# A change to a kernel

A Trainium2 kernel in raw Bass. Each change is traced through the code before it is run; then its result is given, and at the end why.

## The inputs

From the reference program:

~~~python
kernel_name = 'mk_prb_d2_jaxref_r4_0341c4'
~~~

The reference program's inputs, by name, type and shape:

~~~text
L0_attn_hidden_states: float32 [1, 4096, 256]
L0_attn_c_attn_w: float32 [256, 768]
L0_attn_c_attn_b: float32 [768]
L0_attn_c_proj_w: float32 [256, 256]
L0_attn_c_proj_b: float32 [256]
L0_ffn_kernel: bfloat16 [256, 256]
L0_ffn_input_scale: float32 [1]
L0_ffn_kernel_scale: float32 [1]
L0_ffn_bias: bfloat16 [256]
L1_attn_Wqkv: float32 [256, 768]
L1_attn_Wproj: float32 [256, 256]
L1_ffn_n1_w: float32 [256]
L1_ffn_n2_w: float32 [256]
L1_ffn_wq: float32 [256, 256]
L1_ffn_wk: float32 [256, 256]
L1_ffn_wv: float32 [256, 256]
L1_ffn_wo: float32 [256, 256]
L1_ffn_qn_w: float32 [16]
L1_ffn_kn_w: float32 [16]
L1_ffn_gate_w: float32 [4, 256]
L1_ffn_e0_up: float32 [512, 256]
L1_ffn_e0_down: float32 [256, 512]
L1_ffn_e1_w1: float32 [512, 256]
L1_ffn_e1_w2: float32 [512, 256]
L1_ffn_e1_down: float32 [256, 512]
L1_ffn_e2_l1: float32 [512, 256]
L1_ffn_e2_l2: float32 [512, 512]
L1_ffn_e2_l3: float32 [512, 512]
L1_ffn_e2_l4: float32 [256, 512]
L1_ffn_e3_down: float32 [256, 256]
L1_ffn_e3_up: float32 [512, 256]
L1_ffn_e3_out: float32 [256, 512]
~~~

## The kernel

This version passes the check below. Parts that the changes do not touch are left out, as marked.

~~~python
from contextlib import ExitStack
import numpy as np
import concourse.bass as bass
from concourse import mybir
F32 = mybir.dt.float32
BF16 = mybir.dt.bfloat16
F16 = mybir.dt.float16
U32 = mybir.dt.uint32
F32R = mybir.dt.float32r
ALU = mybir.AluOpType
ACT = mybir.ActivationFunctionType
AX = mybir.AxisListType
P = 128
TOKENS, DIM = 4096, 256
HEADS, HEAD_DIM = 16, 16
STRIP = 512
STRIPS = TOKENS // STRIP
BLOCKS = STRIP // P
DC = DIM // P
GROUP = 4
GROUPS = HEADS // GROUP
GCOL = 32
TERMS = ((0, 0), (0, 1), (1, 0), (1, 1), (0, 2), (2, 0))
TROWS = len(TERMS) * HEAD_DIM
MROWS = 3
SCALE = HEAD_DIM ** -0.5
STRIDE = 8
NSTR = TOKENS // STRIDE
NEG0 = -10000.0 / SCALE
NEG1 = -1e30
LN_EPS = 1e-5
RMS_EPS = 1.1920929e-07
MASKED = 64
KEPT = DIM - MASKED
QK = 2 * DIM
FP8_FIRST_NAN = 480.0
EXPERTS = 4
class Signal:
    def __init__(self, nc, ctx, name):
        self.sem, self.count = ctx.enter_context(nc.semaphore(name)), 0
    def mark(self, instruction, by=1):
        instruction.then_inc(self.sem, by)
        self.count += by
        return (self, self.count)
# ... lines 45 to 48 left out
        for mark in marks:
# ... lines 50 to 55 left out
class Slot:
    def __init__(self, tile, load_signal=None, store_signal=None):
        self.tile, self.load_signal, self.store_signal = tile, load_signal, store_signal
        self.readers, self.ready = [], None
class Ring:
    def __init__(self, slots):
        self.slots, self.at = slots, 0
    def take(self):
        slot = self.slots[self.at % len(self.slots)]
        self.at += 1
        old, slot.readers = slot.readers, []
        return slot, old
# ... lines 68 to 71 left out
def _build(nc, ctx, d, out):
    pe, dve, act, pool, sp = nc.tensor, nc.vector, nc.scalar, nc.gpsimd, nc.sync
    w_pe, w_dve, w_act, w_pool, w_sp = (Waiter(e) for e in (pe, dve, act, pool, sp))
    def signal(name):
        return Signal(nc, ctx, name)
    def sbuf(stack, name, shape, dt=F32):
        return stack.enter_context(nc.sbuf_tensor(name, shape, dt))
# ... lines 79 to 81 left out
        store_signals.extend(slot.store_signal for slot in slots if stores)
# ... lines 83 to 90 left out
    def V(instruction):
        return dve_done.mark(instruction)
    def A(instruction):
        return act_done.mark(instruction)
    def G(instruction):
        return pool_done.mark(instruction)
    def T(instruction):
        return pe_done.mark(instruction)
# ... lines 99 to 101 left out
    parts_d = [[scratch(f"parts_scratch{a}_{s}", (QK, TOKENS), BF16) for s in range(3)] for a in range(3)]
    v_d = [scratch(f"v_scratch{a}", (GROUPS, TOKENS, GROUP * GCOL)) for a in range(3)]
    ao_d = [scratch(f"ao_scratch{a}", (TOKENS, DIM)) for a in range(3)]
    psum = ctx.enter_context(nc.psum_tensor("psum", [P, 8, 512], F32))
    const_in = signal("const_in")
    ident = sbuf(ctx, "ident", [P, P])
# ... lines 108 to 130 left out
    def layer_norm(x, xn, stats, small):
        st, mv = stats
# ... lines 133 to 138 left out
        rs, _ = norm_scale(small, mv[:, :, 1], LN_EPS)
        for b in range(BLOCKS):
            m = V(dve.tensor_scalar(xn[:, b, :], x[:, b, :], mv[:, b, 0:1], rs[:, b:b + 1],
                                    ALU.subtract, ALU.mult))
        return m
    def mean_square(x, junk, ms):
        for b in range(BLOCKS):
            m = V(dve.tensor_tensor_reduce(out=junk[:], in0=x[:, b, :], in1=x[:, b, :], scale=1.0 / DIM,
# ... lines 147 to 176 stand in the diff
                     for i in range(n)])
    def split_weight(stack, staging, name, src, n_in, cols):
        lo_col, hi_col = cols
        shape = [P, n_in // P, hi_col - lo_col]
        high, low = sbuf(stack, f"{name}_high", shape, F32R), sbuf(stack, f"{name}_low", shape, F32R)
        view = src.rearrange("(c p) n -> p c n", p=P)
        for c in range(n_in // P):
            slot, readers = staging.take()
            w_sp(*readers)
            part = slot.tile[:, 0:shape[2]]
            w_dve(slot.load_signal.mark(sp.dma_start(part, view[:, c, lo_col:hi_col]), 16))
            w_dve(V(dve.tensor_copy(high[:, c, :], part)))
            m = V(dve.tensor_tensor(low[:, c, :], part, high[:, c, :].bitcast(F32), ALU.subtract))
            slot.readers.append(m)
        return (high, low), m
    def product(out_ap, left, right, chunks):
        pairs = [(l, r, c) for c in range(chunks) for l, r in ((0, 0), (0, 1), (1, 0))]
        for n, (l, r, c) in enumerate(pairs):
            m = pe.matmul(out_ap, left(l, c), right(r, c), start=(n == 0), stop=(n == len(pairs) - 1))
# ... lines 196 to 229 stand in the diff
            dst = v_d[a][g, strip * STRIP:(strip + 1) * STRIP, :].rearrange("(b p) n -> p b n", p=P)
            kept = ve_slot.store_signal.mark(sp.dma_start(dst, ve_slot.tile[:, :, g * GROUP * GCOL:(g + 1) * GROUP * GCOL]), 16)
        return kept
    def v_columns(ve, b, n=1):
        return ve[:, b:b + n, :].rearrange("p b (h n) -> p b h n", n=GCOL)[:, :, :, 0:HEAD_DIM]
    def everyone_waits():
        last = [(s, s.count) for s in [pe_done, dve_done, act_done, pool_done] + store_signals if s.count]
        for w in (w_pe, w_dve, w_act, w_pool, w_sp):
            w(*last)
    with ExitStack() as st1:
# ... lines 240 to 242 left out
        bqk_t = sbuf(st1, "bqk_t", [P, QK // P])
# ... lines 244 to 254 left out
        for tile, src in ((bqkv[:], d["L0_attn_c_attn_b"].partition_broadcast(P)),
                          (bqk_t[:], d["bias_by_feature"]),
                          (bproj[:], d["L0_attn_c_proj_b"].partition_broadcast(P)),
                          (kraw[:], d["L0_ffn_kernel"].rearrange("(c p) n -> p c n", p=P)),
                          (bias8[:], d["L0_ffn_bias"].partition_broadcast(P)),
                          (scales[:, 0:1], d["L0_ffn_input_scale"].partition_broadcast(P)),
# ... lines 261 to 268 left out
        def round_fp8(src, scale_column, width, out_tile, free):
# ... lines 270 to 274 left out
            m = V(dve.tensor_tensor(a, a, b, ALU.subtract))
            w_act(m)
            w_dve(A(act.activation(c, a, ACT.Square)))
            w_act(V(dve.tensor_scalar(c, c, FP8_FIRST_NAN ** 2, 3e38, ALU.is_ge, ALU.mult)))
            w_dve(A(act.activation(c, c, ACT.Square)), *free)
            return V(dve.scalar_tensor_tensor(out=out_tile, in0=c, scalar=0.0, in1=a, op0=ALU.mult, op1=ALU.add))
        xns = ring(st1, "xn_s", 2, [P, BLOCKS, DIM])
        xts = split_ring(st1, "xt", 2, [P, DC, STRIP])
        xqs = ring(st1, "xq_s", 2, [P, DC, STRIP], BF16)
        qkns = ring(st1, "qkn_s", 2, [P, BLOCKS, QK])
# ... lines 285 to 287 left out
        small = sbuf(st1, "ln_small", [P, 4, BLOCKS])
        parts_ring = Ring([Slot(tuple(sbuf(st1, f"part_{s}", [P, 4, STRIP], BF16) for s in range(3))
                                + (sbuf(st1, "part_rest", [P, 4, STRIP]),), None, signal("parts_stored"))])
        store_signals.extend(slot.store_signal for slot in parts_ring.slots)
# ... lines 292 to 299 stand in the diff
                x_slots.append(load_x(strip + 1))
            x = x_slots[strip]
            xn, xn_free = xns.take()
            w_dve(x.ready, *xn_free)
            state[strip] = dict(x=x, xn=xn, normed=layer_norm(x.tile, xn.tile, stats, small))
# ... lines 305 to 311 stand in the diff
            st = state[strip]
            xq, xq_free = xqs.take()
            w_dve(*state.pop("q8_free"), st["xt_ready"])
            high, low = st["xt"].tile
            m_x = V(dve.tensor_tensor(q8_x[:], high[:].bitcast(F32), low[:].bitcast(F32), ALU.add))
# ... lines 317 to 319 left out
            st["xt"].readers.append(m_x)
            state["q8_free"] = [st["xq_ready"]]
        def qkv(strip):
            st = state[strip]
            high_low = st["xt"].tile
            qkn, qkn_free = qkns.take()
            ve, ve_free = ves.take()
            w_pe(st["xt_ready"], m_w)
            w_act(*qkn_free)
            w_dve(*ve_free)
            for b in range(BLOCKS):
# ... lines 331 to 333 left out
                w_act(T(product(bank.tile, lambda l, c: high_low[l][:, c, tok], lambda r, c: wqkv[r][:, c, 0:QK], DC)))
                m_qk = A(act.activation(qkn.tile[:, b, :], bank.tile, ACT.Copy))
                bank.readers.append(m_qk)
                if b % 2 == 0:
                    vbank, readers = v_banks.take()
                    w_pe(*readers)
                m_mm = T(product(vbank.tile[:, b % 2 * DIM:(b % 2 + 1) * DIM], lambda l, c: high_low[l][:, c, tok],
                                 lambda r, c: wqkv[r][:, c, QK:QK + DIM], DC))
                if b % 2 == 1:
                    w_dve(m_mm)
                    for i in (b - 1, b):
                        m_v = V(dve.tensor_tensor(
                            v_columns(ve.tile, i)[:, 0], vbank.tile[:, i % 2 * DIM:(i % 2 + 1) * DIM].rearrange("p (h n) -> p h n", n=HEAD_DIM),
                            bqkv[:, QK:QK + DIM].rearrange("p (h n) -> p h n", n=HEAD_DIM), ALU.add))
                    vbank.readers.append(m_v)
            st["xt"].readers.append(m_mm)
            ve.readers.append(store_v(0, strip, ve, m_v))
# ... lines 351 to 361 stand in the diff
            st = state[strip]
            x = st["x"]
            w_pe(st["xq_ready"], m_kq)
            w_pool(st["normed"])
            for b in range(BLOCKS):
                based = G(pool.tensor_tensor(x.tile[:, b, :], x.tile[:, b, :], bproj[:], ALU.add))
            for half in range(BLOCKS // 2):
                bank, readers = v_banks.take()
                w_pe(*readers)
                for b in (2 * half, 2 * half + 1):
# ... lines 372 to 374 left out
                m_mm = T(m)
# ... lines 376 to 400 left out
        for strip in range(STRIPS):
            more = strip + 1 < STRIPS
# ... lines 403 to 412 left out
    def attend(jobs, stage):
        groups = [(a, g) for a in jobs for g in range(GROUPS)]
        units = [(a, g, j if n % 2 == 0 else STRIPS - 1 - j) for n, (a, g) in enumerate(groups) for j in range(STRIPS)]
        sparse = jobs == (0,)
        with ExitStack() as st:
            keys = ring(st, f"keys_{stage}_", 2, [TROWS + MROWS, GROUP, TOKENS], BF16, loads=True)
            values = ring(st, f"values_{stage}_", 2, [P, TOKENS // P, GROUP * GCOL], loads=True)
            queries = ring(st, f"queries_{stage}_", 8, [TROWS + MROWS, GROUP, STRIP], BF16, loads=True)
            probs = ring(st, f"probs_{stage}_", 6, [P, 2, STRIP])
            maxes = ring(st, f"maxes_{stage}_", 3, [P, GROUP * BLOCKS, STRIPS])
            neg = sbuf(st, f"neg_{stage}", [P, GROUP * BLOCKS])
            neg_rest = sbuf(st, f"neg_rest_{stage}", [P, GROUP * BLOCKS])
            neg_parts = ring(st, f"neg_parts_{stage}_", 2, [P, 3, GROUP * BLOCKS], BF16)
            neg_rows = ring(st, f"neg_rows_{stage}_", 2, [3 * GROUP * BLOCKS, P], BF16)
            outs = ring(st, f"outs_{stage}_", 2, [P, STRIP])
            recips = ring(st, f"recips_{stage}_", 2, [P, BLOCKS, GROUP])
            aos = ring(st, f"aos_{stage}_", 2, [P, BLOCKS, GROUP * HEAD_DIM], stores=True)
            mask_signal = signal(f"masks_{stage}")
            if sparse:
                str_values = ring(st, "str_values_", 2, [P, NSTR // P, GROUP * GCOL], loads=True)
                mask_q = sbuf(st, "mask_q", [P, P // STRIDE], F16)
                mask_k = sbuf(st, "mask_k", [P, 2 * P * STRIDE - STRIP], F16)
                after_bias = sbuf(st, "after_bias", [P, 1])
                w_act(V(dve.memset(after_bias[:], NEG0 * SCALE)))
                tri0_q = sbuf(st, "tri0_q", [P, STRIP], F16)
# ... lines 438 to 471 stand in the diff
                w_sp(*q_readers)
                for n, (part, _) in enumerate(TERMS):
                    src = parts_d[a][part][g * GROUP * HEAD_DIM:(g + 1) * GROUP * HEAD_DIM, j * STRIP:(j + 1) * STRIP]
                    q.ready = q.load_signal.mark(sp.dma_start(
                        q.tile[n * HEAD_DIM:(n + 1) * HEAD_DIM, :, :],
                        src.rearrange("(h e) t -> e h t", e=HEAD_DIM)), 16)
                unit_state[u] = q
            def max_steps(u):
                a, g, j = u
                steps, now = [], {}
                def begin():
                    now["k"], now["q"] = group_buffers[(a, g)][0], unit_state[u]
# ... lines 484 to 559 left out
                def hand_over():
# ... lines 561 to 564 left out
                    turned = bank.tile.bitcast(BF16)[0:3 * GROUP * BLOCKS, 0:P]
# ... lines 566 to 577 left out
            def attend_steps(u):
                a, g, j = u
                k, v, sv = group_buffers[(a, g)]
# ... lines 581 to 672 left out
                def output():
# ... lines 674 to 676 left out
                    for b in range(BLOCKS):
                        m = pe.transpose(bank.tile[:, b * P:(b + 1) * P], o.tile[:, b * P:(b + 1) * P], ident[:])
                    m = T(m)
                    o.readers.append(m)
                    turned = bank.tile.rearrange("p (b h n) -> p b h n", b=BLOCKS, n=GCOL)
                    r, r_free = recips.take()
                    ao, ao_free = aos.take()
                    w_dve(m, *r_free, *ao_free)
                    w_dve(V(dve.reciprocal(r.tile[:], turned[:, :, :, HEAD_DIM])))
                    m = V(dve.tensor_tensor(
                        ao.tile[:].rearrange("p b (h n) -> p b h n", h=GROUP), turned[:, :, :, 0:HEAD_DIM],
                        r.tile[:].unsqueeze(3).broadcast_to([P, BLOCKS, GROUP, HEAD_DIM]), ALU.mult))
                    bank.readers.append(m)
                    r.readers.append(m)
                    w_sp(m)
                    cols = slice(g * GROUP * HEAD_DIM, (g + 1) * GROUP * HEAD_DIM)
                    ao.readers.append(ao.store_signal.mark(sp.dma_start(rows_of(ao_d[a], j)[:, :, cols], ao.tile[:]), 16))
                steps.append(finish)
# ... lines 695 to 705 stand in the diff
                if n + 1 < len(units):
                    ahead.append((0, None, lambda nxt=units[n + 1]: load_queries(nxt)))
                for i, step in enumerate(u_steps):
                    ahead.append((size[n] / len(u_steps), None, step))
# ... lines 710 to 713 left out
            done_ahead, done, at = 0.0, 0.0, 0
            handed_over = set()
            def run_ahead(goal):
                nonlocal done_ahead, at
                while at < len(ahead) and done_ahead < goal:
                    work, unit, step = ahead[at]
                    step()
                    done_ahead += work
                    handed_over.add(unit)
# ... lines 723 to 729 stand in the diff
                if output:
                    main.insert(9, output)
                output = next_output
# ... lines 733 to 741 stand in the diff
    with ExitStack() as st3:
        weights = signal("middle_weights")
        staging = ring(st3, "stage3_", 2, [P, 3 * DIM], loads=True)
        n1 = sbuf(st3, "n1", [P, DIM])
        qkw = sbuf(st3, "qk_norm_w", [P, 2, HEAD_DIM])
        cos = sbuf(st3, "cos", [P, TOKENS // P, HEAD_DIM])
        sin = sbuf(st3, "sin", [P, TOKENS // P, HEAD_DIM])
        xs = ring(st3, "base_in", 2, [P, BLOCKS, DIM], loads=True, stores=True)
        aos = ring(st3, "ao_in", 2, [P, BLOCKS, DIM], loads=True)
        def load_mid(strip):
            got = []
            for r, src in ((xs, base_d), (aos, ao_d[0])):
                slot, readers = r.take()
                w_sp(*readers)
                slot.ready = slot.load_signal.mark(sp.dma_start(slot.tile[:], rows_of(src, strip)), 16)
                got.append(slot)
            return got
        loaded = [load_mid(0)]
        wproj, m_wproj = split_weight(st3, staging, "wproj0", d["L0_attn_c_proj_w"], DIM, (0, DIM))
        for tile, src in ((n1[:], d["L1_ffn_n1_w"].partition_broadcast(P)),
                          (qkw[:, 0, :], d["L1_ffn_qn_w"].partition_broadcast(P)),
                          (qkw[:, 1, :], d["L1_ffn_kn_w"].partition_broadcast(P)),
                          (cos[:], d["c_cos"]), (sin[:], d["c_sin"])):
            w_in = weights.mark(sp.dma_start(tile, src), 16)
        aots = split_ring(st3, "aot", 1, [P, DC, STRIP])
# ... lines 767 to 769 left out
        qkns = ring(st3, "qkn1_s", 2, [P, BLOCKS, QK])
# ... lines 771 to 775 left out
        rots = ring(st3, "rot", 2, [P, QK])
        turns = ring(st3, "turn", 2, [P, QK])
        hsqs = ring(st3, "head_squares", 2, [P, QK])
        hms = sbuf(st3, "head_ms", [P, BLOCKS, 2 * HEADS])
        hsmall = sbuf(st3, "head_small", [P, 4, BLOCKS * 2 * HEADS])
        parts_ring = Ring([Slot(tuple(sbuf(st3, f"part1_{s}", [P, 4, STRIP], BF16) for s in range(3))
                                + (sbuf(st3, "part1_rest", [P, 4, STRIP]),), None, signal("parts1_stored"))])
# ... lines 783 to 799 stand in the diff
                w_pe(*readers)
                for b in (2 * half, 2 * half + 1):
                    m_mm = T(product(bank.tile[:, b % 2 * DIM:(b % 2 + 1) * DIM],
                                     lambda l, c: aot.tile[l][:, c, b * P:(b + 1) * P], lambda r, c: wproj[r][:, c, :], DC))
                w_dve(m_mm)
                x_half = x.tile[:, 2 * half:2 * half + 2, :]
                m = V(dve.tensor_tensor(x_half, x_half, bank.tile.rearrange("p (b n) -> p b n", b=2), ALU.add))
                bank.readers.append(m)
            aot.readers.append(m_mm)
            w_dve(m)
            w_sp(m)
            x.readers.append(x.store_signal.mark(sp.dma_start(rows_of(x1_d, strip), x.tile[:]), 16))
            xn, xn_free = xns.take()
            w_dve(*xn_free)
            normed = layer_norm(x.tile, xn.tile, stats, small)
            x.readers.append(normed)
            w_sp(normed)
            xn.readers.append(xn.store_signal.mark(sp.dma_start(rows_of(xn_d, strip), xn.tile[:]), 16))
            h, h_free = hs.take()
            w_dve(normed, w_in)
            mean_square(xn.tile, junk, ms)
            rs, _ = norm_scale(small, ms[:], RMS_EPS)
            w_dve(*h_free)
            for b in range(BLOCKS):
# ... lines 824 to 835 stand in the diff
            w_pe(xt_ready)
            w_act(*ve_free, ve.ready)
            for b in range(BLOCKS):
                tok = slice(b * P, (b + 1) * P)
                bank, readers = qk_banks.take()
                w_pe(*readers)
                m = T(product(bank.tile, lambda l, c: xt.tile[l][:, c, tok], lambda r, c: w[r][:, c, 0:QK], DC))
                on_qk(b, bank, m)
                if b % 2 == 0:
                    vbank, readers = v_banks.take()
                    w_pe(*readers)
                m_mm = T(product(vbank.tile[:, b % 2 * DIM:(b % 2 + 1) * DIM], lambda l, c: xt.tile[l][:, c, tok],
                                 lambda r, c: w[r][:, c, QK:QK + DIM], DC))
                if b % 2 == 1:
                    w_act(m_mm)
                    for i in (b - 1, b):
                        m_v = A(act.activation(v_columns(ve.tile, i)[:, 0],
# ... lines 853 to 856 left out
        def rotary(strip):
            st = state[strip]
            qkn, qkn_free = qkns.take()
            w_pool(*qkn_free)
            w_dve(*qkn_free)
            def on_qk(b, bank, m):
                blk = strip * BLOCKS + b
                turn_t, turn_free = turns.take()
                rot_t, rot_free = rots.take()
                w_dve(m, *turn_free, *rot_free)
                q4 = bank.tile.rearrange("p (h n two) -> p h n two", h=2 * HEADS, two=2)
                t4 = turn_t.tile[:].rearrange("p (h n two) -> p h n two", h=2 * HEADS, two=2)
                s4 = sin[:, blk, :].rearrange("p (n two) -> p n two", two=2)
                for two in range(2):
                    V(dve.tensor_tensor(t4[:, :, :, two], q4[:, :, :, 1 - two],
                                        s4[:, :, two].unsqueeze(1).broadcast_to([P, 2 * HEADS, HEAD_DIM // 2]), ALU.mult))
                m = V(dve.tensor_tensor(
                    rot_t.tile[:].rearrange("p (h n) -> p h n", n=HEAD_DIM), bank.tile.rearrange("p (h n) -> p h n", n=HEAD_DIM),
                    cos[:, blk, :].unsqueeze(1).broadcast_to([P, 2 * HEADS, HEAD_DIM]), ALU.mult))
                bank.readers.append(m)
                w_pool(m)
                st["rot_ready"] = G(pool.tensor_tensor(qkn.tile[:, b, :], rot_t.tile[:], turn_t.tile[:], ALU.add))
                turn_t.readers.append(st["rot_ready"])
                rot_t.readers.append(st["rot_ready"])
            ve, m_v = projections(1, st["xt"], st["xt_ready"], wr, on_qk)
# ... lines 882 to 892 stand in the diff
            st = state[strip]
            qkn, qkn_free = qkns.take()
            w_act(*qkn_free)
            def on_qk(b, bank, m):
                w_act(m)
                m = A(act.activation(qkn.tile[:, b, :], bank.tile, ACT.Copy))
                bank.readers.append(m)
                sq, sq_free = hsqs.take()
                w_pool(m, *sq_free)
                m = G(pool.tensor_tensor(sq.tile[:], qkn.tile[:, b, :], qkn.tile[:, b, :], ALU.mult))
                w_dve(m)
                m = V(dve.tensor_reduce(hms[:, b, :], sq.tile[:].rearrange("p (h n) -> p h n", n=HEAD_DIM), AX.X, ALU.add))
                sq.readers.append(m)
# ... lines 906 to 911 stand in the diff
            rs, _ = norm_scale(hsmall, hms_flat, RMS_EPS)
            q3 = qkn.tile[:].rearrange("p b (h n) -> p (b h) n", n=HEAD_DIM)
            m = V(dve.tensor_tensor(q3, q3, rs.unsqueeze(2).broadcast_to([P, BLOCKS * 2 * HEADS, HEAD_DIM]), ALU.mult))
            w_pool(m, w_in)
            for i in range(2):
                q4 = qkn.tile[:, :, i * DIM:(i + 1) * DIM].rearrange("p b (h n) -> p b h n", n=HEAD_DIM)
# ... lines 918 to 924 stand in the diff
        turn(0)
# ... lines 926 to 940 stand in the diff
    with ExitStack() as st5:
        HID = 512
        weights = signal("finish_weights")
        aos = ring(st5, "ao_last_in", 2, [P, BLOCKS, DIM], loads=True)
# ... lines 945 to 951 left out
        def load_end(strip):
            got = []
            for r, src in ((aos, ao_d[2]), (xas, xn_d), (aos, ao_d[1]), (x1s, x1_d)):
                slot, readers = r.take()
                w_sp(*readers)
                slot.ready = slot.load_signal.mark(sp.dma_start(slot.tile[:], rows_of(src, strip)), 16)
                got.append(slot)
            return got
        loaded = {0: load_end(0)}
        for tile, src in ((wo[:], d["L1_ffn_wo"].rearrange("(c p) n -> p c n", p=P)[:, :, MASKED:DIM]),
                          (wp[:], d["L1_attn_Wproj"].rearrange("(c p) n -> p c n", p=P)),
                          (n2[:], d["L1_ffn_n2_w"].partition_broadcast(P)), (lower[:], d["c_lower"])):
            w_in = weights.mark(sp.dma_start(tile, src), 16)
        xfs = ring(st5, "xf", 1, [P, BLOCKS, DIM])
        a_ts = ring(st5, "a_t", 2, [P, DC, STRIP])
        xfts = split_ring(st5, "xft", 1, [P, DC, STRIP])
# ... lines 968 to 972 left out
        logit = sbuf(st5, "logit", [P, BLOCKS, EXPERTS])
        prob = sbuf(st5, "prob", [P, BLOCKS, EXPERTS])
        red = sbuf(st5, "red", [P, BLOCKS, 4])
        beats = sbuf(st5, "beats", [P, BLOCKS, EXPERTS, EXPERTS])
# ... lines 977 to 983 stand in the diff
        w = {}
        def matrix(name, n_in, n_out, first=0):
            w[name], mark = split_weight(st5, staging, name, d["L1_ffn_" + name], n_in, (first, n_out))
            w[name + "_ready"] = mark
        def bcast(ap, n):
            return ap.unsqueeze(2).broadcast_to([P, BLOCKS, n])
# ... lines 990 to 999 stand in the diff
            for half in range(BLOCKS // 2):
                bank, readers = o_banks.take()
                w_pe(*readers)
                for b in (2 * half, 2 * half + 1):
                    for c in range(DC):
                        m = pe.matmul(bank.tile[:, b % 2 * KEPT:(b % 2 + 1) * KEPT], a2t.tile[:, c, b * P:(b + 1) * P],
                                      wo[:, c, :], start=(c == 0), stop=(c == DC - 1))
                m_mm = T(m)
                w_dve(m_mm)
                kept = xa.tile[:, 2 * half:2 * half + 2, MASKED:DIM]
                m = V(dve.tensor_tensor(kept, kept, bank.tile[:, 0:2 * KEPT].rearrange("p (b n) -> p b n", b=2), ALU.add))
                bank.readers.append(m)
            a2t.readers.append(m_mm)
            w_dve(m)
            mean_square(xa.tile, junk, ms)
            rs, _ = norm_scale(small, ms[:], RMS_EPS)
            xf, xf_free = xfs.take()
            w_dve(*xf_free)
            for b in range(BLOCKS):
                normed = V(dve.scalar_tensor_tensor(out=xf.tile[:, b, :], in0=xa.tile[:, b, :], scalar=rs[:, b:b + 1],
                                                    in1=n2[:], op0=ALU.mult, op1=ALU.mult))
            for half in range(BLOCKS // 2):
                bank, readers = o_banks.take()
                w_pe(*readers)
                for b in (2 * half, 2 * half + 1):
                    for c in range(DC):
                        m = pe.matmul(bank.tile[:, b % 2 * DIM:(b % 2 + 1) * DIM], a1t.tile[:, c, b * P:(b + 1) * P],
                                      wp[:, c, :], start=(c == 0), stop=(c == DC - 1))
                m_mm = T(m)
                w_dve(m_mm)
                x_half = x1.tile[:, 2 * half:2 * half + 2, :]
                m = V(dve.tensor_tensor(x_half, x_half, bank.tile.rearrange("p (b n) -> p b n", b=2), ALU.add))
                bank.readers.append(m)
            a1t.readers.append(m_mm)
            w_dve(m)
            m_sum = V(dve.tensor_tensor(xa.tile[:], xa.tile[:], x1.tile[:], ALU.add))
            x1.readers.append(m_sum)
            state[strip] = dict(xa=xa, summed=m_sum, xf=xf, normed=normed)
# ... lines 1038 to 1044 stand in the diff
            xft = st["xft"].tile
            st["wts"], wts_free = wts_ring.take()
            wts = st["wts"].tile
            bank, readers = o_banks.take()
            w_pe(st["xft_ready"], w["gate_w_ready"], *readers)
            for b in range(BLOCKS):
                m = product(bank.tile[:, b * EXPERTS:(b + 1) * EXPERTS], lambda l, c: xft[l][:, c, b * P:(b + 1) * P],
                            lambda r, c: w["gate_w"][r][:, c, :], DC)
            w_dve(T(m), (dve_done, dve_done.count))
# ... lines 1054 to 1059 left out
            m = V(dve.tensor_tensor(logit[:], logit[:], bcast(red[:, :, 0], EXPERTS), ALU.subtract))
            w_act(m)
# ... lines 1062 to 1080 left out
        def hidden(src, src_ready, name, n_in, n_out, func, gate=None):
            slot, free = hids.take()
            high, low = slot.tile
# ... lines 1084 to 1122 left out
        loaded[1] = load_end(1)
# ... lines 1124 to 1126 left out
        for strip in range(STRIPS):
            st = state[strip]
            x_t, x_ready = st["xft"].tile, st["xft_ready"]
            first = strip == 0
# ... lines 1131 to 1186 left out
def shape_constants(bf16):
    part = np.arange(P)[:, None]
    col = np.arange(P)[None, :]
    key_after = (part > col)
    own = np.arange(P // STRIDE)[None, :]
    ahead = np.arange(2 * P * STRIDE - STRIP)[None, :]
    inv = (np.float32(1.0) / np.float32(10000.0) ** (np.arange(0, HEAD_DIM, 2, dtype=np.float32) / np.float32(HEAD_DIM)))
    angle = np.arange(TOKENS, dtype=np.float32)[:, None] * inv.astype(np.float32)[None, :]
    cos = np.repeat(np.cos(angle), 2, axis=-1).astype(np.float32)
    sin = np.repeat(np.sin(angle), 2, axis=-1).astype(np.float32)
    sin[:, 0::2] *= -1
    by_block = lambda t: np.ascontiguousarray(t.reshape(TOKENS // P, P, HEAD_DIM).transpose(1, 0, 2))
    lower = np.tile((np.arange(EXPERTS)[None, :] < np.arange(EXPERTS)[:, None])[None], (P, 1, 1))
    return {
        "c_ident": np.eye(P, dtype=np.float32),
        "c_ident_bf": np.eye(P, dtype=np.float32).astype(bf16),
        "c_ident_h": np.eye(P, dtype=np.float16),
        "c_tri_key": (key_after * np.float32(NEG1)).astype(bf16),
        "c_tri_query": (key_after.T * np.float32(NEG1)).astype(bf16),
        "c_tri0_k": np.tile(key_after * NEG0, (1, BLOCKS)).astype(np.float16),
# ... lines 1207 to 1212 stand in the diff
    import concourse.bacc as _bacc
    from concourse import mybir as _mybir
    from concourse.bass_utils import run_bass_kernel_spmd as _run
    nc = _bacc.Bacc("TRN2", target_bir_lowering=False, num_devices=1)
    host = {"L0_attn_hidden_states": np.asarray(inputs["L0_attn_hidden_states"]).reshape(TOKENS, DIM)}
    for name in _PLAIN:
        host[name] = np.asarray(inputs[name])
    for name in _TRANSPOSED:
        host[name] = np.asarray(inputs[name]).T
    host["bias_by_feature"] = np.asarray(inputs["L0_attn_c_attn_b"])[0:QK].reshape(QK // P, P).T
    host["moe_qkv"] = np.concatenate([np.asarray(inputs["L1_ffn_w" + n]).T for n in "qkv"], axis=1)
    host.update(shape_constants(host["L0_ffn_kernel"].dtype))
    arrays, args = {}, {}
    for name, a in host.items():
        a = np.ascontiguousarray(a)
        arrays[f"in_{name}"] = a
        args[name] = nc.dram_tensor(f"in_{name}", a.shape, _mybir.dt.from_np(a.dtype), kind="ExternalInput").ap()
# ... lines 1230 to 1233 left out
~~~

## The check

Each version is built for the chip and then run in the instruction-level simulator with its race detector on. The run must end, and the outputs must be finite and agree with the reference within bounds. A version can fail by a data race, a semaphore race, a deadlock, NaN or inf, wrong values, a read of memory that it has not written, or a refusal by the build. The simulator fills memory that was never written with NaN and refuses most reads of bytes that still belong to an earlier tile.

## Change 1, to the kernel above

~~~diff
--- before.py
+++ after.py
@@ -147,30 +147,30 @@
                                            scalar=0.0, op0=ALU.mult, op1=ALU.add, accum_out=ms[:, b:b + 1]))
             w_dve(m)
         return m
-    def to_features(x, ready, bank_ring, xt, xt_free):
+    def to_features(x, ready, pairs, xt, xt_free):
+        bank, readers = pairs.take()
+        w_pe(ready, *readers)
         for c in range(DC):
-            bank, readers = bank_ring.take()
-            w_pe(ready, *readers)
             for b in range(BLOCKS):
-                m = pe.transpose(bank.tile[:, b * P:(b + 1) * P], x[:, b, c * P:(c + 1) * P], ident[:])
-            turned = T(m)
-            w_act(turned, *xt_free)
-            m = A(act.activation(xt[:, c, :], bank.tile, ACT.Copy))
-            bank.readers.append(m)
+                m = pe.transpose(bank.tile[:, c, b * P:(b + 1) * P], x[:, b, c * P:(c + 1) * P], ident[:])
+        turned = T(m)
+        w_act(turned, *xt_free)
+        m = A(act.activation(xt[:], bank.tile, ACT.Copy))
+        bank.readers.append(m)
         return m, turned
-    def to_split_features(x, ready, bank_ring, slot, free):
+    def to_split_features(x, ready, pairs, slot, free):
         high, low = slot.tile
+        bank, readers = pairs.take()
+        w_pe(ready, *readers)
         for c in range(DC):
-            bank, readers = bank_ring.take()
-            w_pe(ready, *readers)
             for b in range(BLOCKS):
-                m = pe.transpose(bank.tile[:, b * P:(b + 1) * P], x[:, b, c * P:(c + 1) * P], ident[:])
-            turned = T(m)
-            w_act(turned, *free)
-            m = A(act.activation(high[:, c, :], bank.tile, ACT.Copy))
-            w_dve(m, *free)
-            m = V(dve.tensor_tensor(low[:, c, :], bank.tile, high[:, c, :].bitcast(F32), ALU.subtract))
-            bank.readers.append(m)
+                m = pe.transpose(bank.tile[:, c, b * P:(b + 1) * P], x[:, b, c * P:(c + 1) * P], ident[:])
+        turned = T(m)
+        w_act(turned, *free)
+        m = A(act.activation(high[:], bank.tile, ACT.Copy))
+        w_dve(m, *free)
+        m = V(dve.tensor_tensor(low[:], bank.tile, high[:].bitcast(F32), ALU.subtract))
+        bank.readers.append(m)
         return m, turned
     def split_ring(stack, name, n, shape):
         return Ring([Slot((sbuf(stack, f"{name}_high{i}", shape, F32R), sbuf(stack, f"{name}_low{i}", shape, F32R)))
@@ -196,34 +196,41 @@
         return m
     def bank_ring(ids):
         return Ring([Slot(psum[:, i, :], None) for i in ids])
-    def turn_parts(strip, qkn, ready, quad, quad_readers):
-        w_pe(ready, *quad_readers)
-        for f in range(QK // P):
-            for b in range(BLOCKS):
-                m = pe.transpose(quad[:, f, b * P:(b + 1) * P], qkn[:, b, f * P:(f + 1) * P], ident[:])
-        return T(m)
-    def make_parts(a, strip, turned, quad, parts_slot, parts_free, bias=None):
+    def pair_ring(ids):
+        return Ring([Slot(psum[:, i:i + 2, :]) for i in ids])
+    def make_parts(a, strip, qkn, ready, pairs, parts_slot, parts_free, bias=None):
         p1, p2, p3, rest = parts_slot.tile
-        w_act(turned, *parts_free)
-        if bias is None:
-            first = A(act.activation(p1[:], quad, ACT.Copy))
-            w_dve(first)
-            rested = V(dve.tensor_tensor(rest[:], quad, p1[:], ALU.subtract))
-        else:
-            for f in range(QK // P):
-                first = A(act.activation(p1[:, f, :], quad[:, f, :], ACT.Identity, bias=bias[:, f:f + 1]))
+        for half in range(2):
+            bank, readers = pairs.take()
+            fs = slice(2 * half, 2 * half + 2)
+            w_pe(ready, *readers)
+            for i in range(2):
+                f = 2 * half + i
+                for b in range(BLOCKS):
+                    m = pe.transpose(bank.tile[:, i, b * P:(b + 1) * P], qkn[:, b, f * P:(f + 1) * P], ident[:])
+            turned = T(m)
+            w_act(turned, *parts_free)
+            if bias is None:
+                first = A(act.activation(p1[:, fs, :], bank.tile, ACT.Copy))
                 w_dve(first)
-                rested = V(dve.scalar_tensor_tensor(out=rest[:, f, :], in0=quad[:, f, :], scalar=bias[:, f:f + 1],
-                                                    in1=p1[:, f, :], op0=ALU.add, op1=ALU.subtract))
-        w_act(rested)
-        second = A(act.activation(p2[:], rest[:], ACT.Copy))
-        w_pool(second, *parts_free)
-        third = G(pool.tensor_tensor(p3[:], rest[:], p2[:], ALU.subtract))
+                rested = V(dve.tensor_tensor(rest[:, fs, :], bank.tile, p1[:, fs, :], ALU.subtract))
+            else:
+                for i in range(2):
+                    f = 2 * half + i
+                    first = A(act.activation(p1[:, f, :], bank.tile[:, i, :], ACT.Identity, bias=bias[:, f:f + 1]))
+                    w_dve(first)
+                    rested = V(dve.scalar_tensor_tensor(out=rest[:, f, :], in0=bank.tile[:, i, :], scalar=bias[:, f:f + 1],
+                                                        in1=p1[:, f, :], op0=ALU.add, op1=ALU.subtract))
+            bank.readers.append(rested)
+            w_act(rested)
+            second = A(act.activation(p2[:, fs, :], rest[:, fs, :], ACT.Copy))
+            w_pool(second, *parts_free)
+            third = G(pool.tensor_tensor(p3[:, fs, :], rest[:, fs, :], p2[:, fs, :], ALU.subtract))
         w_sp(first, third)
         for s, part in enumerate((p1, p2, p3)):
             dst = parts_d[a][s][:, strip * STRIP:(strip + 1) * STRIP].rearrange("(m p) t -> p m t", p=P)
             kept = parts_slot.store_signal.mark(sp.dma_start(dst, part[:]), 16)
-        return rested, kept
+        return turned, kept
     def store_v(a, strip, ve_slot, ready):
         w_sp(ready)
         for g in range(GROUPS):
@@ -292,8 +299,7 @@
         for slot in ves.slots:
             slot.ready = G(pool.memset(slot.tile[:], 1.0))
         w_dve(*[slot.ready for slot in ves.slots])
-        quads = Ring([Slot(psum[:, 0:4, :], None)])
-        qk_banks, v_banks, t_banks = bank_ring((4, 5)), bank_ring((6,)), bank_ring((7,))
+        pairs, qk_banks, v_banks = pair_ring((0, 2)), bank_ring((4, 5)), bank_ring((6, 7))
         state = {}
         def norm(strip):
             if strip + 1 < STRIPS:
@@ -305,7 +311,7 @@
         def turn(strip):
             st = state[strip]
             xt, xt_free = xts.take()
-            st["xt_ready"], read = to_split_features(st["xn"].tile, st["normed"], t_banks, xt, xt_free)
+            st["xt_ready"], read = to_split_features(st["xn"].tile, st["normed"], pairs, xt, xt_free)
             st["xt"] = xt
             st["xn"].readers.append(read)
         def quantise(strip):
@@ -351,11 +357,8 @@
             st["qkn"], st["qk_ready"] = qkn, m_qk
         def parts(strip):
             st = state[strip]
-            quad, quad_readers = quads.take()
             slot, parts_free = parts_ring.take()
-            turned = turn_parts(strip, st["qkn"].tile, st["qk_ready"], quad.tile, quad_readers)
-            rested, kept = make_parts(0, strip, turned, quad.tile, slot, parts_free, bias=bqk_t)
-            quad.readers.append(rested)
+            turned, kept = make_parts(0, strip, st["qkn"].tile, st["qk_ready"], pairs, slot, parts_free, bias=bqk_t)
             slot.readers.append(kept)
             st["qkn"].readers.append(turned)
         def gemm8(strip):
@@ -438,34 +441,34 @@
                 tri0_k = sbuf(st, "tri0_k", [P, STRIP], F16)
                 for tile, name in ((mask_q, "c_mask_q"), (mask_k, "c_mask_k"), (tri0_q, "c_tri0_q"), (tri0_k, "c_tri0_k")):
                     masks = mask_signal.mark(sp.dma_start(tile[:], d[name]), 16)
-                w_pe(masks)
-            ones = None
             for slot in keys.slots:
-                ones = V(dve.memset(slot.tile[TROWS:TROWS + MROWS, :, :], 1.0))
-            w_pe(ones)
+                w_pe(mask_signal.mark(sp.dma_start(slot.tile[TROWS:TROWS + MROWS, :, :], d["c_ones"]), 16))
             score_pairs = Ring([Slot(psum[:, 0:2, :], None), Slot(psum[:, 2:4, :], None)])
             pv_banks, side_banks = bank_ring((4,)), bank_ring((5, 6, 7))
             group_buffers, unit_state = {}, {}
-            def load_group(u):
+            def load_keys(u):
                 a, g, _ = u
-                if (a, g) not in group_buffers:
-                    k, k_readers = keys.take()
-                    v, v_readers = values.take()
-                    w_sp(*k_readers, *v_readers)
-                    for n, (_, part) in enumerate(TERMS):
-                        src = parts_d[a][part][DIM + g * GROUP * HEAD_DIM:DIM + (g + 1) * GROUP * HEAD_DIM, :]
-                        k.ready = k.load_signal.mark(sp.dma_start(
-                            k.tile[n * HEAD_DIM:(n + 1) * HEAD_DIM, :, :],
-                            src.rearrange("(h e) t -> e h t", e=HEAD_DIM)), 16)
-                    v.ready = v.load_signal.mark(sp.dma_start(
-                        v.tile[:], v_d[a][g].rearrange("(b p) n -> p b n", p=P)), 16)
-                    sv = None
-                    if sparse:
-                        sv, sv_readers = str_values.take()
-                        w_sp(*sv_readers)
-                        sv.ready = sv.load_signal.mark(sp.dma_start(
-                            sv.tile[:], v_d[a][g].rearrange("(c p e) n -> p c e n", p=P, e=STRIDE)[:, :, STRIDE - 1, :]), 16)
-                    group_buffers[(a, g)] = (k, v, sv)
+                k, k_readers = keys.take()
+                w_sp(*k_readers)
+                for n, (_, part) in enumerate(TERMS):
+                    src = parts_d[a][part][DIM + g * GROUP * HEAD_DIM:DIM + (g + 1) * GROUP * HEAD_DIM, :]
+                    k.ready = k.load_signal.mark(sp.dma_start(
+                        k.tile[n * HEAD_DIM:(n + 1) * HEAD_DIM, :, :],
+                        src.rearrange("(h e) t -> e h t", e=HEAD_DIM)), 16)
+                group_buffers[(a, g)] = [k, None, None]
+            def load_values(u):
+                a, g, _ = u
+                v, v_readers = values.take()
+                w_sp(*v_readers)
+                v.ready = v.load_signal.mark(sp.dma_start(
+                    v.tile[:], v_d[a][g].rearrange("(b p) n -> p b n", p=P)), 16)
+                sv = None
+                if sparse:
+                    sv, sv_readers = str_values.take()
+                    w_sp(*sv_readers)
+                    sv.ready = sv.load_signal.mark(sp.dma_start(
+                        sv.tile[:], v_d[a][g].rearrange("(c p e) n -> p c e n", p=P, e=STRIDE)[:, :, STRIDE - 1, :]), 16)
+                group_buffers[(a, g)][1:] = [v, sv]
             def load_queries(u):
                 a, g, j = u
                 q, q_readers = queries.take()
@@ -695,11 +698,14 @@
                 return steps, output
             last_of_group = set(units[STRIPS - 1::STRIPS])
             size = [NSTR // P + 1 if sparse else BLOCKS * (j + 1) for _, _, j in units]
-            lead = max(size) + (2 if sparse else 4)
+            def lead():
+                return size[0] + 2 if sparse else min(max(size) + 4, 10 + (2 * BLOCKS * done) ** 0.5)
             ahead = []
+            load_keys(units[0])
             load_queries(units[0])
-            load_group(units[0])
-            load_group(units[STRIPS])
+            load_values(units[0])
+            load_keys(units[STRIPS])
+            load_values(units[STRIPS])
             late = None
             for n, u in enumerate(units):
                 u_steps, hand_over = max_steps(u)
@@ -723,7 +729,7 @@
                     at += 1
             output = None
             for n, u in enumerate(units):
-                run_ahead(done + lead)
+                run_ahead(done + lead())
                 while u not in handed_over:
                     run_ahead(done_ahead + 1e-6)
                 main, next_output = attend_steps(u)
@@ -733,9 +739,10 @@
                 for step in main:
                     step()
                     done += size[n] / len(main)
-                    run_ahead(done + lead)
+                    run_ahead(done + lead())
                 if u in last_of_group and n + 1 + STRIPS < len(units):
-                    load_group(units[n + 1 + STRIPS])
+                    load_keys(units[n + 1 + STRIPS])
+                    load_values(units[n + 1 + STRIPS])
             output()
         everyone_waits()
     attend((0,), "sparse")
@@ -783,17 +790,19 @@
         store_signals.extend(slot.store_signal for slot in parts_ring.slots)
         for slot in ves.slots:
             slot.ready = G(pool.memset(slot.tile[:], 1.0))
-        quads = Ring([Slot(psum[:, 0:4, :], None)])
-        qk_banks, v_banks, t_banks = bank_ring((4, 5)), bank_ring((6,)), bank_ring((7,))
+        pairs, qk_banks, v_banks = pair_ring((0, 2)), bank_ring((4, 5)), bank_ring((6, 7))
         state = {}
-        def residual(strip):
+        def turn_attention(strip):
             if strip + 1 < STRIPS:
                 loaded.append(load_mid(strip + 1))
-            x, ao = loaded[strip]
+            ao = loaded[strip][1]
             aot, aot_free = aots.take()
-            aot_ready, read = to_split_features(ao.tile, ao.ready, t_banks, aot, aot_free)
+            aot_ready, read = to_split_features(ao.tile, ao.ready, pairs, aot, aot_free)
             ao.readers.append(read)
-            w_pe(aot_ready, m_wproj)
+            state[strip] = dict(aot=aot, aot_ready=aot_ready)
+        def residual(strip):
+            x, aot = loaded[strip][0], state[strip]["aot"]
+            w_pe(state[strip]["aot_ready"], m_wproj)
             w_dve(x.ready)
             for half in range(BLOCKS // 2):
                 bank, readers = v_banks.take()
@@ -824,12 +833,12 @@
                 m = V(dve.scalar_tensor_tensor(out=h.tile[:, b, :], in0=xn.tile[:, b, :], scalar=rs[:, b:b + 1],
                                                in1=n1[:], op0=ALU.mult, op1=ALU.mult))
             xn.readers.append(m)
-            state[strip] = dict(xn=xn, normed=normed, h=h, h_normed=m)
+            state[strip].update(xn=xn, normed=normed, h=h, h_normed=m)
         def turn(strip):
             st = state[strip]
             for name, src, ready in (("xt", "xn", "normed"), ("ht", "h", "h_normed")):
                 st[name], free = xts.take()
-                st[name + "_ready"], read = to_split_features(st[src].tile, st[ready], t_banks, st[name], free)
+                st[name + "_ready"], read = to_split_features(st[src].tile, st[ready], pairs, st[name], free)
                 st[src].readers.append(read)
         def projections(a, xt, xt_ready, w, on_qk):
             ve, ve_free = ves.take()
@@ -882,11 +891,8 @@
             ve.readers.append(store_v(1, strip, ve, m_v))
             st["rot"] = qkn
         def parts(strip, a, qkn, ready):
-            quad, quad_readers = quads.take()
             slot, parts_free = parts_ring.take()
-            turned = turn_parts(strip, qkn.tile, ready, quad.tile, quad_readers)
-            rested, kept = make_parts(a, strip, turned, quad.tile, slot, parts_free)
-            quad.readers.append(rested)
+            turned, kept = make_parts(a, strip, qkn.tile, ready, pairs, slot, parts_free)
             slot.readers.append(kept)
             qkn.readers.append(turned)
         def head_norm(strip):
@@ -906,6 +912,10 @@
                 st["squared"] = m
             ve, m_v = projections(2, st["ht"], st["ht_ready"], wf, on_qk)
             ve.readers.append(store_v(2, strip, ve, m_v))
+            st["heads"] = qkn
+        def scale_heads(strip):
+            st = state[strip]
+            qkn = st["heads"]
             hms_flat = hms[:].rearrange("p b h -> p (b h)")
             w_dve(st["squared"])
             w_dve(V(dve.tensor_scalar(hms_flat, hms_flat, 1.0 / HEAD_DIM, None, ALU.mult)))
@@ -918,7 +928,8 @@
                 for b in range(BLOCKS):
                     m = G(pool.tensor_tensor(q4[:, b], q4[:, b],
                                              qkw[:, i, :].unsqueeze(1).broadcast_to([P, HEADS, HEAD_DIM]), ALU.mult))
-            st["heads"], st["heads_ready"] = qkn, m
+            st["heads_ready"] = m
+        turn_attention(0)
         residual(0)
         wr, m_wr = split_weight(st3, staging, "w_rotary", d["L1_attn_Wqkv"], DIM, (0, 3 * DIM))
         wf, m_wf = split_weight(st3, staging, "w_moe_qkv", d["moe_qkv"], DIM, (0, 3 * DIM))
@@ -926,15 +937,19 @@
         w_pe(m_wr, m_wf)
         for strip in range(STRIPS):
             st = state[strip]
-            if strip + 1 < STRIPS:
+            more = strip + 1 < STRIPS
+            if more:
+                turn_attention(strip + 1)
+            rotary(strip)
+            if more:
                 residual(strip + 1)
-            rotary(strip)
             if strip > 0:
                 parts(strip - 1, 2, state[strip - 1]["heads"], state[strip - 1]["heads_ready"])
             head_norm(strip)
+            if more:
+                turn(strip + 1)
             parts(strip, 1, st["rot"], st["rot_ready"])
-            if strip + 1 < STRIPS:
-                turn(strip + 1)
+            scale_heads(strip)
         parts(STRIPS - 1, 2, state[STRIPS - 1]["heads"], state[STRIPS - 1]["heads_ready"])
     everyone_waits()
     attend((1, 2), "dense")
@@ -977,7 +992,7 @@
         ties = sbuf(st5, "ties", [P, BLOCKS, EXPERTS, EXPERTS])
         rank = sbuf(st5, "rank", [P, BLOCKS, EXPERTS])
         wts_ring = ring(st5, "wts", 2, [P, BLOCKS, EXPERTS])
-        t_banks, o_banks, h_banks = bank_ring((0, 1)), bank_ring((2, 3)), bank_ring((4, 5, 6, 7))
+        turn_pair, o_banks, h_banks = pair_ring((0,)), bank_ring((2, 3)), bank_ring((4, 5, 6, 7))
         w_dve(w_in)
         w_pe(w_in)
         state = {}
@@ -990,10 +1005,10 @@
         def combine(strip):
             ao2, xa, ao1, x1 = loaded.pop(strip)
             a2t, a2t_free = a_ts.take()
-            t2, read = to_features(ao2.tile, ao2.ready, t_banks, a2t.tile, a2t_free)
+            t2, read = to_features(ao2.tile, ao2.ready, turn_pair, a2t.tile, a2t_free)
             ao2.readers.append(read)
             a1t, a1t_free = a_ts.take()
-            t1, read = to_features(ao1.tile, ao1.ready, t_banks, a1t.tile, a1t_free)
+            t1, read = to_features(ao1.tile, ao1.ready, turn_pair, a1t.tile, a1t_free)
             ao1.readers.append(read)
             w_pe(t1, t2)
             w_dve(x1.ready, xa.ready)
@@ -1038,7 +1053,7 @@
         def turn(strip):
             st = state[strip]
             st["xft"], free = xfts.take()
-            st["xft_ready"], read = to_split_features(st["xf"].tile, st["normed"], t_banks, st["xft"], free)
+            st["xft_ready"], read = to_split_features(st["xf"].tile, st["normed"], turn_pair, st["xft"], free)
             st["xf"].readers.append(read)
         def router(strip):
             st = state[strip]
@@ -1207,6 +1222,7 @@
         "c_tri0_q": np.tile(key_after.T * NEG0, (1, GROUP)).astype(np.float16),
         "c_mask_q": ((STRIDE * own + STRIDE - 1 > part) * NEG0).astype(np.float16),
         "c_mask_k": ((STRIDE * part + STRIDE - 1 > ahead) * NEG0).astype(np.float16),
+        "c_ones": np.ones((MROWS, GROUP, TOKENS), dtype=bf16),
         "c_cos": by_block(cos), "c_sin": by_block(sin), "c_lower": lower.astype(np.float32),
     }
 def kernel(**inputs):
~~~

### Trace

1. Hunks in order.
 - `to_features`, `to_split_features`: one two-bank slot per call instead of one bank per `c`. There are 8 transposes, one ACT copy, and one DVE subtract over [P, 2, 512].
 - `make_parts`: absorbs `turn_parts`; two halves, one pair each. It returns `turned`.
 - Stage 1 and stage 3 rings: pairs (0,1) and (2,3), `qk_banks` 4,5, `v_banks` 6,7; `t_banks` and `quads` are gone.
 - `attend`: the ones rows of `keys` come by DMA from `c_ones` on `mask_signal`; `load_group` is split; `lead` becomes a function.
 - Stage 3: `turn_attention` and `scale_heads` are split out, and the loop is reordered.
 - Stage 5: `turn_pair` on banks 0,1.
 - `c_ones` is added to the host constants.

2. `to_split_features`. Does the merged copy leave a bank exposed? PE waits `ready, *readers` and writes banks i and i+1. `turned = T(m)` marks the last of 8, and matmuls complete in program order. ACT waits it, reads both banks and writes `high[:]` ([P,2,512] on each side). DVE waits ACT and subtracts. `bank.readers.append(m)` holds the DVE mark, which follows the ACT read, so the next PE write to the pair is ordered behind both. ACT and DVE never read one bank together, because of `w_dve(m, *free)`. In `to_features` the ACT copy is the sole reader and is recorded.

3. `make_parts`, half 0 then half 1. Half 0 takes pair (0,1), half 1 takes (2,3). In the bias branch ACT may work on the second bank while DVE reads the first; those are different banks. The next use of a pair waits `rested`, the last DVE mark of its half. `rest` of the next strip: DVE writes after `w_dve(first)`, `first` follows `parts_free`, and that store follows `third`, which follows `second`. So both readers of the old `rest` are finished. The store waits `first, third` of half 1; counts on ACT and Pool are monotonic, which covers half 0, and p2 is covered through `third`. The returned `turned` is the second half's mark, so `qkn` is freed only after all 16 transposes.

4. Stage 1 ring users. `v_banks` with two slots: in `qkv`, b=0 takes 6, b=2 takes 7, each with `vbank.readers.append(m_v)`. `gemm8` takes from the same ring; the lines that record its readers are left out.

5. The ones rows, written by `w_pe(mask_signal.mark(sp.dma_start(slot.tile[TROWS:TROWS + MROWS, :, :], d["c_ones"]), 16))`. The source is (3, 4, 4096) bf16, the destination partitions 96–98 by 4×4096 BF16, so shapes and dtype agree provided `L0_ffn_kernel` is bf16, as `c_ident_bf` and `c_tri_key` already use it. `host.update(shape_constants(...))` makes the argument under that name. The previous stage's users of those bytes are held off by `everyone_waits()`, which includes SP after the sparse stage.

6. The counts on `mask_signal`. Sparse: four mask loads bring the count to 64 on paper. The first trip issues a DMA and makes PE wait for 80; the second issues another and makes PE wait for 96. SP has no wait between these six DMAs: `w_pe` stalls PE only. Can the wait for 80 be met by something other than the first five? A DMA raises its semaphore engine by engine as pieces land, and the Trainium skill states, for DMAs, that completion is not FIFO per issuing queue and that two in-flight DMAs sharing one semaphore can let an earlier threshold pass on the later one's increments. So 64 + 16 of the sixth DMA reaches 80 with the fifth not landed.

7. Dense stage: no masks, so the trips wait for 16 and then 32. The second DMA can supply the 16. The ambiguity is in both stages.

8. Does the second wait repair it? PE runs no instruction between the two waits, and the final 96 (or 32) is the full total, so the first matmul reads landed rows; the data itself is ordered. The first wait remains one that different increments can meet, which the check names as a failure by itself. The removed form had no such wait: `w_pe(masks)` waited on the last of four, and the ones came from in-order DVE marks. Elsewhere the printed code keeps to that form: `k.ready` is the last of six loads, `kept` the last store, `w_in` the last weight load, and `split_weight` has a signal per slot. Whether `Waiter` merges waits is in left-out lines; the call itself carries the mark of 80 before the second DMA is issued.

9. `load_keys`/`load_values`. `begin()` reads index 0 only; `attend_steps` unpacks all three after `load_values(units[0])` has run. Group 2 is loaded after n=7 (`units[16]`), once, so dropping the membership test loads nothing twice.

10. `lead()`. Sparse sizes are all equal, so `size[0] + 2` equals the old lead. Dense starts at 10 and is capped by `max(size) + 4`, never larger than before; `while u not in handed_over` still forces what is needed. `done` is bound before the first call. No ring is reused further ahead than earlier.

11. Stage 3 order. `turn_attention(1)` issues `load_mid(2)` into slot 0, whose `x` readers came from `residual(0)` and `ao` reader from `turn_attention(0)`. The middle trip, strip 3, loads strip 5 into slot 1, released by `residual(3)`, emitted at strip 2. The last trip skips it. The one-slot `aots` is retaken after `residual` appended `m_mm`. `qkns`: `rotary(s+1)` waits `parts(s,1)`, and `head_norm(s+1)` follows `parts(s,2)`. `scale_heads(s)` reads `hms` before `head_norm(s+1)` rewrites it, both on DVE with marks between. `w_dve(st["squared"])` is kept, and through it Pool's reads of `qkn` precede the in-place scaling. `state[strip].update` keeps the dictionary made by `turn_attention`.

12. Deadlock: every wait names a mark emitted earlier, so no cycle appears. Stage 5's `turn_pair` has one slot; its second call waits the first's ACT copy, which needs only finished transposes.

13. Weighing. PSUM, the stage 3 reorder and the key bytes all close. One place does not: two DMAs in flight on `mask_signal` with an intermediate wait at 80, then at 16 in the dense stage. It does not depend on data and is met at the start of the sparse attention. The forecast is a semaphore race; the remaining doubt is whether the detector treats same-queue DMA increments as ordered, or the waits are merged.

Verdict before the run: it fails with a semaphore race (chance of passing: 33 in 100).

### Result

The version failed with a semaphore race.

~~~text
SemaphoreRace: PE (I-1859) waits for semaphore $131 masks_sparse >= 80, which can be met by SP (I-1823) (incremented it to 16), SP (I-1824) (incremented it to 32), SP (I-1825) (incremented it to 48), SP (I-1826) (incremented it to 64), SP (I-1827) (incremented it to 80) and also by SP (I-1824) (incremented it to 32), SP (I-1825) (incremented it to 48), SP (I-1826) (incremented it to 64), SP (I-1827) (incremented it to 80), SP (I-1829) (incremented it to 96): on hardware the wait may pass after either.
~~~

## Trying a fix

Step 6 found it, and step 7 its dense twin: PE's wait for 80 on masks_sparse should count SP I-1823 to I-1827, but I-1829, the second ones load, can stand in for I-1823. One wait after the loop, at the signal's full total, removes both intermediate thresholds.

~~~diff
--- before.py
+++ after.py
@@ -443,5 +443,6 @@
                     masks = mask_signal.mark(sp.dma_start(tile[:], d[name]), 16)
             for slot in keys.slots:
-                w_pe(mask_signal.mark(sp.dma_start(slot.tile[TROWS:TROWS + MROWS, :, :], d["c_ones"]), 16))
+                ones = mask_signal.mark(sp.dma_start(slot.tile[TROWS:TROWS + MROWS, :, :], d["c_ones"]), 16)
+            w_pe(ones)
             score_pairs = Ring([Slot(psum[:, 0:2, :], None), Slot(psum[:, 2:4, :], None)])
             pv_banks, side_banks = bank_ring((4,)), bank_ring((5, 6, 7))
~~~

PE now waits once, for 96 in the sparse stage and 32 in the dense one. Each needs every increment of its signal, so no other set can meet it, and it covers the masks and both ones loads before the first matmul. No space or count changes, and SP waits for nothing new. The remaining risk is a second fault, in the stage 3 reorder or in left-out users of the new rings, that the early stop hid. Chance of passing: 80 in 100.

The patched version passed the check.

The pass confirms that one wait at each signal's total leaves the check no ambiguous threshold, and that the early stop hid no second fault that the check reports. It was not run on a chip and does not show that the early pass harmed data. The patch removes the wait that the check refuses and keeps the DMA-loaded ones rows. By the printed lines it only quiets the check: no PE work stands between the two old waits, and the second was already for the full total, so PE is held to the same point as before the patch.

## Why change 1 failed

The rule that decides the case comes from the Trainium skill's DMA page: DMAs in flight together need not finish in issue order, so when they share a semaphore, a later one can fill the count of a wait meant for an earlier one. An increment that the wait does not count is safe when it is ordered after the wait, or after the increments that the wait counts. The sixth load's increment is ordered after neither.

Before the change, `w_pe(masks)` waited for all four mask loads, the full total of the signal, and the ones rows were ordered by DVE marks.

By the printed lines the chip would likely not be harmed by the early pass: the second trip makes PE wait for the total, so no read is exposed. This rests on `Waiter`, whose body is left out.

The trace in hindsight. Step 6 decided the case and holds. One statement in step 3 is false: half 0 does not always take pair (0,1), because `to_split_features` takes from the same `pairs` ring. In stage 3 nine takes precede `parts(0, 2, ...)`, so its half 0 gets banks 2 and 3. The step's conclusion stands, since each take waits for the readers of whichever slot it gets. Step 12 says too much in that the ACT copy "needs only finished transposes": `w_act(turned, *xt_free)` also waits for the earlier readers of the slot it writes. Those marks were emitted earlier, so its conclusion stands too. Step 6 pictured the fifth load as the missing one, while the message's alternative lacks the first; both are five of the six.

The failing run settles the doubts in steps 8 and 13: the detector does not order DMA increments of one queue, and the intermediate wait was not merged away. Step 4's `gemm8` readers rest on left-out lines.

Step 7's dense-stage twin is not in the message. The patched version lacks it too, because `w_pe(ones)` there waits for 32.

To carry over. When a change lets several DMAs in flight raise one semaphore, list every wait on it. A wait below their full total can be met by a later DMA in place of an earlier one, unless the later increment is ordered after the wait or after the increments that the wait counts.
